# A change to a kernel

A Trainium2 kernel in Tile. Each change is traced through the code before it is run; then its result is given, and at the end why.

## The inputs

From the reference program:

~~~python
kernel_name = 'mk_seq_postln_d1_jaxref_r4_43dfb8'
~~~

The reference program's inputs, by name, type and shape:

~~~text
L0_attn_x: float32 [8, 1024, 256]
L0_attn_Wq: float32 [256, 1024]
L0_attn_bq: float32 [1024]
L0_attn_Wk: float32 [256, 1024]
L0_attn_bk: float32 [1024]
L0_attn_Wv: float32 [256, 1024]
L0_attn_bv: float32 [1024]
L0_attn_Wo: float32 [1024, 256]
L0_attn_bo: float32 [256]
L0_ffn_in_proj_w: float32 [768, 256]
L0_ffn_in_proj_b: float32 [768]
L0_ffn_out_proj_w: float32 [256, 256]
L0_ffn_out_proj_b: float32 [256]
L0_ffn_ln1_g: float32 [256]
L0_ffn_ln1_b: float32 [256]
L0_ffn_ln2_g: float32 [256]
L0_ffn_ln2_b: float32 [256]
L0_ffn_wg: float32 [256, 8]
L0_ffn_w1: float32 [8, 256, 1024]
L0_ffn_b1: float32 [8, 1024]
L0_ffn_w2: float32 [8, 1024, 256]
L0_ffn_b2: float32 [8, 256]
~~~

## The kernel

This version passes the check below. Parts that the changes do not touch are left out, as marked.

~~~python
from contextlib import ExitStack
import concourse.bass as bass
import concourse.tile as tile
from concourse import mybir
from concourse.masks import make_identity, make_upper_triangular
from concourse._compat import with_exitstack
FP = mybir.dt.float32
BF = mybir.dt.bfloat16
I32 = mybir.dt.int32
ET = mybir.EngineType
AF = mybir.ActivationFunctionType
ALU = mybir.AluOpType
AX = mybir.AxisListType
PSUM = bass.MemoryType.PSUM
P = 128
D = 256
DC = D // P
H1, C1 = 16, 64
HID = H1 * C1
L, N = 8, 1024
NT = L * N // P
NJ = N // P
E, FF = 8, 1024
FC = FF // P
CAP = L * N // E
RW = 2 * D + 1
EARLY = 2
EPS = 1e-5
MASKED = 1e30
@with_exitstack
def fused_kernel(ctx: ExitStack, tc: tile.TileContext, a: dict, out: bass.AP):
    nc = tc.nc
    const = ctx.enter_context(tc.tile_pool(name="const", bufs=1))
    small = ctx.enter_context(tc.tile_pool(name="small", bufs=4))
    ident = const.tile([P, P], FP, name="ident")
    make_identity(nc, ident)
    mhalf = const.tile([P, 1], FP, name="mhalf")
    nc.gpsimd.memset(mhalf, -0.5)
    dram = ctx.enter_context(tc.tile_pool(name="dram", bufs=1, space=bass.MemoryType.DRAM))
    x1_d = dram.tile([L * N, D], FP, name="x1_d")
    rows_d = dram.tile([L * N, RW], FP, name="rows_d")
    def norm_scalars(r):
        st = small.tile([P, 6], FP, name="st")
        nc.vector.bn_stats(out=st, in_=r)
        mv = small.tile([P, 2], FP, name="mv")
        nc.vector.bn_aggr(out=mv, in_=st)
        ve = small.tile([P, 1], FP, name="ve")
        nc.gpsimd.tensor_scalar(ve, mv[:, 1:2], EPS, None, ALU.add)
        rs = small.tile([P, 1], FP, name="rs")
        nc.gpsimd.tensor_tensor(rs, ve, mhalf, ALU.pow)
        return mv[:, 0:1], rs
    phase_a(tc, a, ident, x1_d, norm_scalars)
    late = ctx.enter_context(tc.tile_pool(name="late", bufs=1))
    keep = {
        "w12": late.tile([P, DC, E, D], FP, name="w12"),
        "acc": late.tile([P, E, D], FP, name="acc"),
        "hot": late.tile([P, E, NT], FP, name="hot"),
        "gain": late.tile([P, D], FP, name="gain"),
        "red": late.tile([P, NT], FP, name="red"),
    }
    constants(nc, late, keep)
    nc.scalar.dma_start(keep["gain"], a["ln2_g"].partition_broadcast(P))
    phase_b(tc, a, ident, x1_d, rows_d, keep, norm_scalars)
    phase_c(tc, a, ident, rows_d, keep, out)
def constants(nc, late, keep):
    def new(name, shape):
        keep[name] = late.tile(shape, FP, name=name)
        return keep[name]
    def count(name, shape, pattern, base, step):
        nc.gpsimd.iota(
            new(name, shape), pattern=pattern, base=base, channel_multiplier=step, allow_small_or_imprecise_dtypes=True
        )
    nc.gpsimd.memset(new("ones", [P, P]), 1.0)
    make_upper_triangular(nc, new("before", [P, P]), val=1.0, diag=False)
    rank = new("rank", [P, E])
# ... lines 76 to 81 left out
    count("place", [P, NT], [[P, NT]], 0, 1)
    count("column", [P, P], [[1, P]], 0, 0)
    nc.gpsimd.memset(new("quarter", [P, 1]), 0.25 * EPS)
def phase_a(tc, a, ident, x1_d, norm_scalars):
    nc = tc.nc
    G = 4
    NR = 4
    with (
        tc.tile_pool(name="aw", bufs=1) as wp,
        tc.tile_pool(name="ax", bufs=2) as xp,
        tc.tile_pool(name="ae", bufs=8) as ep,
        tc.tile_pool(name="aone", bufs=1) as op,
        tc.tile_pool(name="apair", bufs=3, space=PSUM) as pq,
        tc.tile_pool(name="aps", bufs=1, space=PSUM) as pps,
        tc.manual_schedule(),
    ):
# ... lines 98 to 100 left out
        def load(t):
            xT = xp.tile([P, DC, P], FP, name="xT")
            nc.sync.dma_start(xT, xT_d[:, :, t * P : (t + 1) * P])
            xT_of[t] = xT
        load(0)
        w, bias = {}, {}
        for n in ("k", "q", "v"):
            w[n] = wp.tile([P, DC, HID], FP, name=f"w{n}")
            nc.sync.dma_start(w[n], a[f"W{n}"].rearrange("(c p) f -> p c f", p=P))
        for n in ("k", "q"):
            bias[n] = wp.tile([P, HID], FP, name=f"b{n}")
            nc.scalar.dma_start(bias[n], a[f"b{n}"].partition_broadcast(P))
        nc.vector.tensor_scalar(bias["q"], bias["q"], C1**-0.5, None, ALU.mult)
        bv = wp.tile([P, HID // P], FP, name="bv")
        nc.scalar.dma_start(bv, a["bv"].rearrange("(c p) -> p c", p=P), allow_slow_non_contiguous=True)
        wo = wp.tile([P, HID // P, D], FP, name="wo")
        nc.sync.dma_start(wo, a["Wo"].rearrange("(c p) d -> p c d", p=P))
        bo = wp.tile([P, D], FP, name="bo")
        nc.scalar.dma_start(bo, a["bo"].partition_broadcast(P))
        sel = wp.tile([P, 4, 32], BF, name="sel")
        late = wp.tile([P, 32], BF, name="late")
        tri = ep.tile([P, 2, 512], FP, name="e")[:, 0, 0:P]
        nc.gpsimd.memset(tri, -MASKED)
        nc.gpsimd.affine_select(
            out=tri, in_=tri, pattern=[[-1, P]], compare_op=ALU.is_gt, fill=0.0, base=0, channel_multiplier=1
        )
        for u in range(4):
# ... lines 128 to 130 left out
        HH = HID // 2
        lim = {}
        for n, big in (("hi", 3e38), ("lo", -3e38)):
            lim[n] = wp.tile([P, HH], FP, name=f"lim_{n}")
            nc.vector.memset(lim[n], big)
            nc.vector.memset(lim[n].rearrange("p (h c) -> p h c", c=C1)[:, :, 0:1], -big)
        odd = wp.tile([P, 1], FP, name="odd")
        nc.vector.tensor_reduce(odd, ident.rearrange("p (t s) -> p s t", s=2)[:, 1, :], AX.X, ALU.add)
        minus = wp.tile([P, 4], FP, name="minus")
# ... lines 140 to 144 left out
        for i in range(2):
            Ls.append(wp.tile([P, 16, 4, 32], FP, name=f"L{i}"))
            R = wp.tile([P, 4, 8, C1], FP, name=f"R{i}")
            nc.gpsimd.memset(R, 0.0)
            Rs.append(R)
            V = wp.tile([P, 2, H1, 4, 32], FP, name=f"V{i}")
# ... lines 151 to 154 left out
        def preset(i):
            nc.vector.tensor_copy(Ls[i], minus[:, None, :, None].to_broadcast([P, 16, 4, 32]))
        preset(0)
        event = wp.tile([1, 1], FP, name="event")
        wait = mybir.DependencyInfo(mybir.DependencyClass.Sync, mybir.DependencyReason.DATA)
        nd = wp.tile([P, 2, HID], FP, name="nd")
        state = {}
        def proj_k(t, half):
            if half == 0:
                state["k", t] = xp.tile([P, HID], FP, name="k")
            k = state["k", t]
            cols = slice(half * 512, half * 512 + 512)
            ps = pps.tile([P, 512], FP, name="ps")
            for c in range(DC):
                nc.tensor.matmul(ps, xT_of[t][:, c, :], w["k"][:, c, cols], start=c == 0, stop=c == DC - 1)
            nc.vector.tensor_tensor(k[:, cols], ps, bias["k"][:, cols], ALU.add)
        def proj_v(t, half):
            if half == 0:
                state["vT", t] = op.tile([P, HID // P, P], FP, name="vT")
            vT = state["vT", t]
            ps = pps.tile([P, 512], FP, name="ps")
# ... lines 176 to 191 left out
        def spread_v(t, ww, part):
            src = state["vT", t].rearrange("p i (w u a b) -> p i w u a b", w=2, u=4, a=4)
            V = Vs[ww].rearrange("p j (i r) u (a b) -> p j i r u a b", r=2, a=4)
            for qd in (2 * part, 2 * part + 1):
                for aa in range(4):
                    nc.vector.tensor_copy(
                        V[32 * aa : 32 * aa + 32, qd % 2, :, qd // 2, :, aa, 0:4],
                        src[32 * qd : 32 * qd + 32, :, ww, :, aa, :],
                    )
        def proj_q(t, half):
            if half == 0:
                state["qm", t] = xp.tile([P, 2, HID], FP, name="qm")
            qm = state["qm", t]
            cols = slice(half * 512, half * 512 + 512)
            ps = pps.tile([P, 512], FP, name="ps")
            for c in range(DC):
                nc.tensor.matmul(ps, xT_of[t][:, c, :], w["q"][:, c, cols], start=c == 0, stop=c == DC - 1)
            nc.vector.scalar_tensor_tensor(
                qm[:, 0, cols], ps, C1**-0.5, bias["q"][:, cols], ALU.mult, ALU.add
            )
        def extrema(t, half):
            k = state["k", t]
            cols = slice(half * HH, half * HH + HH)
            hi = op.tile([P, HH], FP, name="hi")
            nc.vector.tensor_tensor_scan(hi, lim["hi"], k[:, cols], 0.0, ALU.min, ALU.max)
            lo = op.tile([P, HH], FP, name="lo")
            nc.vector.tensor_tensor_scan(lo, lim["lo"], k[:, cols], 0.0, ALU.max, ALU.min)
            state["hilo", t, half] = hi, lo
        def maxima(t, half):
            qm = state["qm", t]
            hi, lo = state["hilo", t, half]
            cols = slice(half * HH, half * HH + HH)
            nc.vector.tensor_tensor(hi, hi, qm[:, 0, cols], ALU.mult)
            nc.vector.tensor_tensor(lo, lo, qm[:, 0, cols], ALU.mult)
            nc.vector.tensor_tensor(qm[:, 1, cols], hi, lo, ALU.max)
        def build(t, r):
# ... lines 228 to 230 left out
            R = Rs[r % 2].rearrange("(x b s) c h i -> x b s c (h i)", b=4, s=2)
# ... lines 232 to 246 left out
        def gather(r):
            one = nc.gpsimd.memset(event, 0.0)
            for _, dma in state["moved"]:
                tc.add_manual_dep(one.ins, dma.ins.name, wait, reason="operands")
            state["ready", r % 2] = one, state["moved"]
        def scores(t, c, which):
# ... lines 253 to 255 left out
            pair = [pq.tile([P, 2, 512], FP, name="pair") for _ in range(2)]
# ... lines 257 to 271 left out
            for x, h in enumerate(heads):
                for u in range(4):
# ... lines 274 to 283 left out
                    tc.add_manual_dep(one.ins, ready.ins.name, wait, reason="operands")
# ... lines 285 to 288 left out
            for i in range(2):
                e = ep.tile([P, 2, 512], FP, name="e")
# ... lines 291 to 293 left out
        def sums(t, c, which):
            ww = c // 4
            h0 = (c % 4) * G
            ps = pps.tile([P, 512], FP, name="sum")
# ... lines 298 to 319 left out
            if which == 0:
                state["S", t, c] = xp.tile([P, 4, G, C1], FP, name="S")
            S = state["S", t, c]
# ... lines 323 to 334 left out
        def divide(t, part):
            if part == 0:
                state["att", t] = op.tile([P, HID], FP, name="att")
            att = state["att", t]
            cols = slice(part * 256, part * 256 + 256)
            nc.vector.reciprocal(att[:, cols], nd[:, 1, cols])
            nc.vector.tensor_tensor(att[:, cols], att[:, cols], nd[:, 0, cols], ALU.mult)
        def store(t):
            nc.sync.dma_start(x1_d[t * P : (t + 1) * P, :], state["x1o", t])
        def turn(t, half):
            if half == 0:
                state["attT", t] = op.tile([P, HID // P, P], FP, name="attT")
            att, attT = state["att", t], state["attT", t]
            ps = pps.tile([P, 512], FP, name="ps")
            for i in range(4):
                c = 4 * half + i
                nc.tensor.transpose(ps[:, i * P : (i + 1) * P], att[:, c * P : (c + 1) * P], ident)
            nc.scalar.copy(attT[:, 4 * half : 4 * half + 4, :], ps)
        def residual(t):
            xr = xp.tile([P, D], FP, name="xr")
            nc.sync.dma_start(xr, x_d[:, t, :])
            state["xr", t] = xr
        def residual_bias(t):
            xr = state["xr", t]
            nc.vector.tensor_tensor(xr, xr, bo, ALU.add)
        def output(t, half):
            attT = state["attT", t]
            if half == 0:
                state["po", t] = pps.tile([P, 512], FP, name="ps")
            ps = state["po", t]
            for c in range(4 * half, 4 * half + 4):
                nc.tensor.matmul(
                    ps[:, :D], attT[:, c, :], wo[:, c, :], start=c == 0, stop=c == HID // P - 1
                )
            if half == 1:
                r = op.tile([P, D], FP, name="r")
                nc.vector.tensor_tensor(r, ps[:, :D], state["xr", t], ALU.add)
                state["r", t] = r, norm_scalars(r)
        def normal(t):
            r, (mean, rs) = state["r", t]
            o = xp.tile([P, D], FP, name="x1o")
            nc.vector.tensor_scalar(o, r, mean, rs, ALU.subtract, ALU.mult)
            state["x1o", t] = o
# ... lines 378 to 381 left out
        after = {4: ("-", turn, 0), 5: ("-", turn, 1)}
# ... lines 383 to 399 left out
        def side(t, job):
            if job is None:
                return
            which, fn, *args = job
            tt = t + {"+": 1, "": 0, "-": -1, "--": -2}[which]
            if 0 <= tt < NT:
                fn(tt, *args)
# ... lines 407 to 421 left out
        before = None
        for t in range(NT + 1):
            live, more = t < NT, t + 1 < NT
            for c in range(8):
                if live:
                    scores(t, c, 2)
                if c % 2 == 1 and (live and c < 7 or more):
                    gather((c + 1) // 2 % 4)
                if before is not None:
                    sums(*before, 1)
                    before = None
                if c == 0 and more:
                    load(t + 1)
                if live and c % 2 == 0 and c < 6:
                    build(t, c // 2 + 1)
                elif c == 6 and more:
                    build(t + 1, 0)
                if c == 4 and t > 1:
                    store(t - 2)
                for job in fill_a.get(c, ()):
# ... lines 442 to 445 left out
                if live:
                    scores(t, c, 1)
                    sums(t, c, 0)
                    before = (t, c)
                for job in fill_b.get(c, ()):
                    side(t, job)
                side(t, after.get(c))
        normal(NT - 1)
        store(NT - 1)
def phase_b(tc, a, ident, x1_d, rows_d, keep, norm_scalars):
    nc = tc.nc
    HW = 64
    B = P // L
    NB = P // B
    with (
        tc.tile_pool(name="bw", bufs=1) as wp,
        tc.tile_pool(name="bgroup", bufs=2) as gp,
        tc.tile_pool(name="bx", bufs=3) as xp,
        tc.tile_pool(name="bwork", bufs=2) as kp,
        tc.tile_pool(name="bsc", bufs=2, space=PSUM) as p2,
        tc.tile_pool(name="bps", bufs=1, space=PSUM) as p1,
        tc.tile_pool(name="bfill", bufs=3, space=PSUM) as pf,
        tc.manual_schedule(),
    ):
        wi = wp.tile([P, DC, 3 * D], FP, name="wi")
        nc.scalar.dma_start(wi, a["in_wT"].rearrange("(c p) f -> p c f", p=P))
        bqk = wp.tile([P, 4], FP, name="bqk")
# ... lines 473 to 475 left out
        for n in ("in_b_v", "out_b", "ln1_g", "ln1_b", "ln2_b"):
            rows[n] = wp.tile([P, D], FP, name=f"row_{n}")
            nc.scalar.dma_start(rows[n], a[n].partition_broadcast(P))
        wout = wp.tile([P, DC, D], FP, name="wout")
        nc.sync.dma_start(wout, a["out_wT"].rearrange("(c p) f -> p c f", p=P))
        wg = wp.tile([P, DC, E], FP, name="wg")
        nc.sync.dma_start(wg, a["wg"].rearrange("(c p) e -> p c e", p=P))
        b1 = wp.tile([P, FC, E], FP, name="b1")
        nc.sync.dma_start(b1, a["b1T"].rearrange("(c p) e -> p c e", p=P))
        w12, acc = keep["w12"], keep["acc"]
        nc.gpsimd.memset(acc, 0.0)
        nc.sync.dma_start(acc[0:1].rearrange("p e d -> p (e d)"), a["b2"].rearrange("(o e) d -> o (e d)", o=1))
        rep = wp.tile([P, L, B], BF, name="rep")
        other = wp.tile([P, L, B], BF, name="other")
        nc.vector.memset(rep, 0.0)
        nc.vector.memset(other, 0.0)
        for h in range(2):
            r = slice(h * HW, h * HW + B)
            nc.vector.tensor_copy(rep[r], ident[r, None, r].to_broadcast([B, L, B]))
            nc.vector.tensor_scalar(other[r], rep[r], -1.0, MASKED, ALU.add, ALU.mult)
        G = {}
        x1_v = x1_d.rearrange("(l j p) d -> j p l d", p=P, j=NJ)
        rows_v = rows_d.rearrange("(l j p) d -> j p l d", p=P, j=NJ)
        hot_v = keep["hot"].rearrange("p e (l j) -> p j l e", j=NJ)
        red_v = keep["red"].rearrange("p (l j) -> p j l", j=NJ)
        def load_x(j):
            G["x", j] = xp.tile([P, L, D], FP, name="x")
            nc.sync.dma_start(G["x", j], x1_v[j])
        def turn_x(j, l0):
            if l0 == 0:
                G["xT", j] = wp.tile([P, DC, NB, L, B], FP, name="xT")
                G["qk", j] = gp.tile([P, DC, 2, N], FP, name="qk")
            ps = pf.tile([P, 512], FP, name="fill")
            for l in range(2):
                for c in range(DC):
                    n = 2 * l + c
                    nc.tensor.transpose(
                        ps[:, n * P : (n + 1) * P], G["x", j][:, l0 + l, c * P : (c + 1) * P], ident
                    )
            for l in range(2):
                nc.vector.tensor_copy(
                    G["xT", j][:, :, :, l0 + l, :],
                    ps[:, l * D : (l + 1) * D].rearrange("p (c b n) -> p c b n", c=DC, n=B),
                )
        def project_qk(j, c, which, half):
            xT = G["xT", j].rearrange("p c b l n -> p c (b l n)")
            cols = slice(half * 512, half * 512 + 512)
            ch = which * DC + c
            ps = pf.tile([P, 512], FP, name="fill")
            for d in range(DC):
                nc.tensor.matmul(
                    ps, wi[:, d, ch * P : (ch + 1) * P], xT[:, d, cols], start=d == 0, stop=d == DC - 1
                )
            nc.scalar.activation(
                G["qk", j][:, c, which, cols],
                ps,
                AF.Identity,
# ... lines 533 to 535 left out
        def project_v(j, b0):
            xT = G["xT", j].rearrange("p c b l n -> p c b (l n)")
            if b0 == 0:
                G["v", j] = gp.tile([P, NB, D], FP, name="v")
            ps = pf.tile([P, 512], FP, name="fill")
            for b in range(2):
                for d in range(DC):
                    nc.tensor.matmul(
                        ps[:, b * D : (b + 1) * D],
                        xT[:, d, b0 + b, :],
# ... lines 546 to 549 left out
            nc.vector.tensor_tensor(
                G["v", j][:, b0 : b0 + 2, :],
                ps.rearrange("p (b d) -> p b d", b=2),
                rows["in_b_v"][:, None, :].to_broadcast([P, 2, D]),
                ALU.add,
            )
        def scores(j, c, ib):
            qk = G["qk", j]
            sc = p2.tile([P, 2, 512], FP, name="sc")
            prs = [slice(h * HW, (h + 1) * HW) for h in range(2)]
            for h in range(2):
                nc.tensor.matmul(
                    sc[:, h, :].rearrange("p (b k) -> p b k", b=4),
                    rep[prs[h]].rearrange("p l n -> p (l n)"),
                    other[prs[h]].rearrange("p l n -> p (l n)")[:, None, :].to_broadcast([HW, 4, P]),
                    start=True,
                    stop=False,
                    skip_group_check=True,
                )
            for b in range(4):
                cols = slice((4 * ib + b) * P, (4 * ib + b + 1) * P)
                for h in range(2):
                    nc.tensor.matmul(
                        sc[:, h, b * P : (b + 1) * P],
                        qk[prs[h], c, 0, cols],
                        qk[prs[h], c, 1, cols],
                        start=False,
                        stop=b == 3,
                        skip_group_check=True,
                    )
            mx = kp.tile([P, 8], FP, name="mx")
            nc.vector.tensor_reduce(mx, sc.rearrange("p h (b k) -> p (h b) k", b=4), AX.X, ALU.max)
            nc.vector.tensor_scalar(mx, mx, -1.0, None, ALU.mult)
            s = kp.tile([P, 8, P], FP, name="s")
            sm = kp.tile([P, 8], FP, name="sm")
            return sc, mx, s, sm
        def weights(state, half):
            sc, mx, s, sm = state
            for g in range(4 * half, 4 * half + 4):
                nc.scalar.activation(
                    s[:, g, :],
                    sc[:, g // 4, (g % 4) * P : (g % 4 + 1) * P],
                    AF.Exp,
                    bias=mx[:, g : g + 1],
                    accum_out=sm[:, g : g + 1],
                )
        def normed(state):
            sc, mx, s, sm = state
            nc.vector.reciprocal(sm, sm)
            nc.vector.tensor_tensor(s, s, sm[:, :, None].to_broadcast([P, 8, P]), ALU.mult)
        def turn_s(state):
            pt, s = state[0], state[2]
            for g in range(8):
                nc.tensor.transpose(pt[:, g // 4, (g % 4) * P : (g % 4 + 1) * P], s[:, g, :], ident)
            sT = kp.tile([P, 8, P], FP, name="sT")
            nc.scalar.copy(sT, pt)
            return sT
        def weighted(j, c, ib, sT):
            if c == 0 and ib == 0:
                G["oT", j] = gp.tile([P, DC, L, P], FP, name="oT")
            ps = pf.tile([P, 512], FP, name="fill")
            for b in range(4):
                for h in range(2):
                    ch = (2 * c + h) * HW
                    nc.tensor.matmul(
                        ps[h * HW : (h + 1) * HW, b * P : (b + 1) * P],
                        G["v", j][:, 4 * ib + b, ch : ch + HW],
                        sT[:, 4 * h + b, :],
                        start=True,
                        stop=True,
                        skip_group_check=True,
                    )
            nc.scalar.copy(
                G["oT", j][:, c, :, 64 * ib : 64 * ib + 64].rearrange("p l (b n) -> p b l n", n=B),
                ps.rearrange("p (b l n) -> p b l n", b=4, n=B),
            )
        def residual(j, l0):
            xb = kp.tile([P, 2, D], FP, name="xb")
            nc.gpsimd.tensor_tensor(
                xb, G["x", j][:, l0 : l0 + 2, :], rows["out_b"][:, None, :].to_broadcast([P, 2, D]), ALU.add
            )
            return xb
        def output(j, l0):
            xb = residual(j, l0)
            ps = pf.tile([P, 512], FP, name="fill")
            for l in range(2):
                for c in range(DC):
                    nc.tensor.matmul(
                        ps[:, l * D : (l + 1) * D],
                        G["oT", j][:, c, l0 + l, :],
                        wout[:, c, :],
                        start=c == 0,
                        stop=c == DC - 1,
                    )
            r = kp.tile([P, 2, D], FP, name="r")
            nc.vector.tensor_tensor(r, ps.rearrange("p (l d) -> p l d", l=2), xb, ALU.add)
            G["r", j, l0] = r, [norm_scalars(r[:, l, :]) for l in range(2)]
        def normal(j, l0):
            r, sc = G["r", j, l0]
            yx = kp.tile([P, 2, 2 * D], FP, name="yx")
            y = yx[:, :, :D]
            G["y", j, l0] = y
            for l in range(2):
                nc.vector.tensor_scalar(y[:, l, :], r[:, l, :], sc[l][0], sc[l][1], ALU.subtract, ALU.mult)
            both = [P, 2, D]
            for n, op in (("ln1_g", ALU.mult), ("ln1_b", ALU.add)):
                nc.gpsimd.tensor_tensor(y, y, rows[n][:, None, :].to_broadcast(both), op)
            nc.gpsimd.tensor_tensor(
                yx[:, :, D:], G["x", j][:, l0 : l0 + 2, :], rows["ln2_b"][:, None, :].to_broadcast(both), ALU.add
            )
            nc.sync.dma_start(rows_v[j][:, l0 : l0 + 2, : 2 * D], yx)
        def turn_y(j, l0):
            y = G["y", j, l0]
            ps = pf.tile([P, 512], FP, name="fill")
            for l in range(2):
                for c in range(DC):
                    n = 2 * l + c
                    nc.tensor.transpose(
                        ps[:, n * P : (n + 1) * P], y[:, l, c * P : (c + 1) * P], ident
                    )
            yT = kp.tile([P, 4, P], FP, name="yT")
            nc.scalar.copy(yT, ps)
            G["yT", j, l0] = yT
        def logits(j, l0):
            yT = G["yT", j, l0]
            ps = pf.tile([P, 512], FP, name="fill")
            for l in range(2):
                for c in range(DC):
                    nc.tensor.matmul(
                        ps[:, l * E : (l + 1) * E],
                        yT[:, 2 * l + c, :],
                        wg[:, c, :],
                        start=c == 0,
                        stop=c == DC - 1,
                    )
            if l0 == 0:
                G["lg", j] = kp.tile([P, L, E], FP, name="lg")
            nc.vector.tensor_copy(
                G["lg", j][:, l0 : l0 + 2, :], ps[:, : 2 * E].rearrange("p (l e) -> p l e", l=2)
            )
        def over_experts(v):
            return v[:, :, None].to_broadcast([P, L, E])
        def exps(j):
            lg = G["lg", j]
            top = kp.tile([P, L], FP, name="top")
            nc.vector.tensor_reduce(top, lg, AX.X, ALU.max)
            nc.vector.tensor_tensor(lg, lg, over_experts(top), ALU.subtract)
            nc.scalar.activation(lg, lg, AF.Exp)
        def choice(j):
            lg = G["lg", j]
            total = kp.tile([P, L], FP, name="total")
            nc.vector.tensor_reduce(total, lg, AX.X, ALU.add)
            nc.vector.reciprocal(total, total)
            nc.vector.tensor_tensor(lg, lg, over_experts(total), ALU.mult)
            gate = kp.tile([P, L, 1], FP, name="gate")
            nc.vector.tensor_reduce(gate[:, :, 0], lg, AX.X, ALU.max)
            nc.sync.dma_start(rows_v[j][:, :, 2 * D :], gate, allow_slow_non_contiguous=True)
            rank = keep["rank"][:, None, :].to_broadcast([P, L, E])
            nc.vector.tensor_tensor(lg, lg, over_experts(gate[:, :, 0]), ALU.is_equal)
            nc.vector.tensor_tensor(lg, lg, rank, ALU.mult)
            nc.vector.tensor_reduce(red_v[:, j], lg, AX.X, ALU.max)
            nc.vector.tensor_tensor(hot_v[:, j], rank, over_experts(red_v[:, j]), ALU.is_equal)
        def load_expert(e, piece, w1=True):
            f0 = piece * 2 * P
            G["we", e, piece] = []
            for n in ("w1", "w2") if w1 else ("w2",):
                w = kp.tile([P, 2, D], FP, name=n)
                src = a["w1T" if n == "w1" else n][e, f0 : f0 + 2 * P, :]
                nc.sync.dma_start(w, src.rearrange("(c p) d -> p c d", p=P))
                G["we", e, piece].append(w)
        def expert(e, piece):
            w1, w2 = G["we", e, piece]
            if piece == 0:
                G["pw", e] = p1.tile([P, 512], FP, name="pw")
            pw = G["pw", e]
            for i in range(2):
                fc = piece * 2 + i
                for d in range(DC):
                    nc.tensor.matmul(
                        pw[:, d * D : (d + 1) * D],
                        w1[:, i, d * P : (d + 1) * P],
                        w2[:, i, :],
                        start=fc == 0 and d == 0,
                        stop=fc == FC - 1,
                        skip_group_check=True,
                    )
            expert_bias(e, piece)
            if piece == 3:
                nc.scalar.copy(w12[:, :, e, :], pw.rearrange("p (c d) -> p c d", c=DC))
            following = 4 * e + piece + 2
            if following < 4 * EARLY:
                load_expert(*divmod(following, 4))
        def expert_bias(e, piece):
            for i in range(2):
                fc = piece * 2 + i
                nc.vector.scalar_tensor_tensor(
                    acc[:, e, :], G["we", e, piece][-1][:, i, :], b1[:, fc, e : e + 1], acc[:, e, :], ALU.mult, ALU.add
                )
        def fills(j):
            o = [[], [], [], []]
            nxt, prv = j + 1, j - 1
            N = nxt < NJ
            O = prv >= 0
            X = 0 <= j < E - EARLY
            def put(part, ok, fn, *args):
                if ok:
                    o[part].append((fn, *args))
            put(0, N, turn_x, nxt, 0)
            put(0, N, turn_x, nxt, 2)
            put(0, N, turn_x, nxt, 4)
            put(0, O, output, prv, 0)
            put(0, N, turn_x, nxt, 6)
            put(0, O, output, prv, 2)
            put(0, X, expert_bias, EARLY + j, 0)
            put(0, O, normal, prv, 0)
            put(0, N, project_qk, nxt, 0, 0, 0)
            put(1, O, normal, prv, 2)
            put(1, O, turn_y, prv, 0)
            put(1, O, output, prv, 4)
            put(1, N, project_qk, nxt, 0, 0, 1)
            put(1, O, logits, prv, 0)
            put(1, O, normal, prv, 4)
            put(1, O, turn_y, prv, 2)
            put(1, X, expert_bias, EARLY + j, 1)
            put(1, N, project_v, nxt, 0)
            put(1, O, logits, prv, 2)
            put(1, N, project_qk, nxt, 0, 1, 0)
            put(2, O, turn_y, prv, 4)
            put(2, O, output, prv, 6)
            put(2, N, project_qk, nxt, 0, 1, 1)
            put(2, O, logits, prv, 4)
            put(2, O, normal, prv, 6)
            put(2, X, expert_bias, EARLY + j, 2)
            put(2, N, project_v, nxt, 2)
            put(2, N, project_qk, nxt, 1, 0, 0)
            put(2, N, project_v, nxt, 4)
            put(3, O, turn_y, prv, 6)
            put(3, N, project_qk, nxt, 1, 0, 1)
            put(3, N, project_v, nxt, 6)
            put(3, O, logits, prv, 6)
            put(3, O, exps, prv)
            put(3, X, expert_bias, EARLY + j, 3)
            put(3, N, project_qk, nxt, 1, 1, 0)
            put(3, O, choice, prv)
            put(3, N, project_qk, nxt, 1, 1, 1)
            if j == NJ - 1:
                for n in range(4):
                    for i in range(EARLY):
                        k = EARLY * n + i
                        put(n, True, expert, *divmod(k, 4))
            return o
        before = None
        for j in range(-1, NJ + 1):
            if j < 0:
                load_x(0)
                load_x(1)
            parts = fills(j)
            for n in range(4):
                work = list(parts[n])
                def some(k):
                    for _ in range(k):
                        if work and not (n == 0 and before and work[0][0] is output):
                            fn, *args = work.pop(0)
                            fn(*args)
                live = 0 <= j < NJ
                if live:
                    if j < E - EARLY:
                        load_expert(EARLY + j, n, False)
                    if j == NJ - 2 and n > 1:
                        load_expert(0, n - 2)
                    c, ib = divmod(n, 2)
# ... lines 821 to 833 left out
                if live:
                    before = j, c, ib, st
                if n == 2 and 0 <= j and j + 2 < NJ:
                    load_x(j + 2)
def phase_c(tc, a, ident, rows_d, keep, out):
    nc = tc.nc
    ST = CAP // P
    Q = 4
    NQ = NT // Q
    with (
        tc.tile_pool(name="cone", bufs=1) as op,
        tc.tile_pool(name="cwork", bufs=4) as kp,
        tc.tile_pool(name="crow", bufs=5) as gp,
        tc.tile_pool(name="cnorm", bufs=3) as np_,
        tc.tile_pool(name="cexp", bufs=3) as xp,
        tc.tile_pool(name="cp", bufs=3, space=PSUM) as pp,
        tc.tile_pool(name="cw", bufs=1, space=PSUM) as pw,
        tc.tile_pool(name="cq", bufs=4, space=PSUM) as pq,
        tc.manual_schedule(),
    ):
        hot, red, first, place = keep["hot"], keep["red"], keep["first"], keep["place"]
        flat = hot.rearrange("p e t -> p (e t)")
        def new(name, shape=(P, NT)):
            return op.tile(list(shape), FP, name=name)
        def tt(o, x, y, alu):
            nc.vector.tensor_tensor(o, x, y, alu)
        ex = {}
        def load(e):
            if e < E:
                ex[e] = [xp.tile([P, FC, D], FP, name=n) for n in ("w1", "w2")]
                for tile_, n in zip(ex[e], ("w1T", "w2")):
                    nc.sync.dma_start(tile_, a[n][e].rearrange("(c p) d -> p c d", p=P))
        def expert(e, fc):
            w1, w2 = ex[e]
            if fc == 0:
                ex["w", e] = pw.tile([P, DC * D], FP, name="pw")
# ... lines 870 to 883 left out
        def some(k):
            for _ in range(k):
                if pieces:
                    expert(*pieces.pop(0))
        for e in range(EARLY, EARLY + 3):
            load(e)
        p_in = pp.tile([P, 512], FP, name="ps")
        nc.tensor.matmul(p_in, keep["before"], flat, start=True, stop=True)
        p_tot = pp.tile([P, 512], FP, name="ps")
        nc.tensor.matmul(p_tot, keep["ones"], flat, start=True, stop=True)
        slot = new("slot")
# ... lines 895 to 906 left out
        p_over = pp.tile([P, 512], FP, name="ps")
        nc.tensor.matmul(p_over[:, :NT], keep["before"], over, start=True, stop=True)
        nc.tensor.matmul(p_over[:, NT : 2 * NT], keep["ones"], over, start=True, stop=True)
# ... lines 910 to 917 left out
        nc.vector.tensor_tensor_scan(skip, keep["ones"][:, :E], free, 0.0, ALU.mult, ALU.add)
# ... lines 919 to 932 left out
        ALL = [P, NT, E]
# ... lines 934 to 955 left out
        K, KD = 8, 2
        p_tok = pq.tile([P, 512], FP, name="pr")
        column = keep["column"]
        for k in range(NT // K):
            ts = slice(K * k, K * k + K)
            is_low = np_.tile([P, K, P], BF, name="is_low")
# ... lines 962 to 967 left out
            is_high = np_.tile([P, K, NT], BF, name="is_high")
# ... lines 969 to 974 left out
            both = np_.tile([P, K, 2, NT], BF, name="both")
# ... lines 976 to 995 left out
        token = op.tile([P, NT], I32, name="token")
# ... lines 997 to 1003 left out
        gap = op.tile([1, 1], FP, name="gap")
        def gather(q, i):
            if i == 0:
                st["g", q] = gp.tile([P, Q, RW], FP, name="g")
            t = Q * q + i
            nc.gpsimd.indirect_dma_start(
                out=st["g", q][:, i, :],
                out_offset=None,
                in_=rows_d,
                in_offset=bass.IndirectOffsetOnAxis(ap=token[:, t : t + 1], axis=0),
            )
        def turned(q, pair):
            g = st["g", q]
            pt = pp.tile([P, 512], FP, name="ps")
            for i in range(2):
                for c in range(DC):
                    n = 2 * i + c
                    nc.tensor.transpose(
                        pt[:, n * P : (n + 1) * P], g[:, 2 * pair + i, c * P : (c + 1) * P], ident
                    )
            xT = kp.tile([P, 4, P], FP, name="xT")
            nc.scalar.copy(xT, pt)
            st["xT", q, pair] = xT
        def product(q, pair):
            e = Q * q // ST
            xT = st["xT", q, pair]
            pr = pq.tile([P, 512], FP, name="pr")
# ... lines 1031 to 1049 left out
        def spread(q, k, i, row):
            turn = q + 1 + k
            if turn not in moments:
                moments[turn] = kp.tile([P, 2, Q, 2], FP, name="mv"), set()
            moments[turn][1].add(k)
            s6 = kp.tile([P, 6], FP, name="s6")
            nc.vector.bn_stats(out=s6, in_=row)
            nc.vector.bn_aggr(out=moments[turn][0][:, k, i, :], in_=s6)
        def blend(q, pair):
            g, pr = st["g", q], st["pr", q, pair]
            if pair == 0:
                st["gate", q] = kp.tile([P, Q], FP, name="gate")
                tt(st["gate", q], g[:, :, 2 * D], valid[:, Q * q : Q * q + Q], ALU.mult)
                st["z", q] = np_.tile([P, Q, D], FP, name="z")
# ... lines 1064 to 1074 left out
        def roots(turn):
            if turn in moments:
                mv, ks = moments[turn]
                mv = mv[:, min(ks) : max(ks) + 1]
                h = kp.tile([P, 2, Q], FP, name="h")[:, : len(ks)]
                nc.scalar.activation(h, mv[:, :, :, 1], AF.Sqrt, bias=keep["quarter"], scale=0.25)
                st["h", turn] = mv, h, min(ks)
        def scales(turn):
            if turn in moments:
                mv, h, k0 = st["h", turn]
                n = mv.shape[1]
                ve = kp.tile([P, 2, Q], FP, name="ve")[:, :n]
                rs = kp.tile([P, 2, Q], FP, name="rs")[:, :n]
                nm = kp.tile([P, 2, Q], FP, name="nm")[:, :n]
# ... lines 1089 to 1093 left out
                for k in range(n):
                    st["scale", k0 + k, turn - 1 - k0 - k] = rs[:, k], nm[:, k]
        def normed(k, q):
            src, dst = st["zn"[k], q], np_.tile([P, Q, D], FP, name="no"[k])
            rs, nm = st["scale", k, q]
            for i in range(Q):
                nc.scalar.activation(
                    dst[:, i, :], src[:, i, :], AF.Identity, bias=nm[:, i : i + 1], scale=rs[:, i : i + 1]
                )
            st["no"[k], q] = dst
        def join(q):
            n = st["n", q]
            tt(n, n, keep["gain"][:, None, :].to_broadcast([P, Q, D]), ALU.mult)
            tt(n, n, st["g", q][:, :, D : 2 * D], ALU.add)
            for i in range(Q):
                spread(q, 1, i, n[:, i, :])
        def scatter(q, i):
# ... lines 1111 to 1119 left out
            for others in scattered:
                tc.declare_no_dep(one.ins, others.ins, reason="rows of their own")
            scattered.append(one)
        order = [
            (gather, -2, 0),
# ... lines 1125 to 1144 left out
        for r in range(-2, NQ + 2):
            for fn, d, *args in order:
                if d is None:
                    fn(*args or (r,))
                elif 0 <= r - d < NQ:
                    if fn is normed:
                        fn(*args, r - d)
                    else:
                        fn(r - d, *args)
def kernel(**inputs):
# ... lines 1155 to 1158 left out
    at = {n[len("L0_attn_") :]: x for n, x in v.items() if n.startswith("L0_attn_")}
    ff = {n[len("L0_ffn_") :]: x for n, x in v.items() if n.startswith("L0_ffn_")}
    x = at["x"].reshape(L * N, D)
    arrays = {
# ... lines 1163 to 1165 left out
        "bo": at["bo"],
        "in_wT": ff["in_proj_w"].T,
        "in_b_qk": ff["in_proj_b"][: 2 * D],
        "in_b_v": ff["in_proj_b"][2 * D :],
        "out_wT": ff["out_proj_w"].T,
        "out_b": ff["out_proj_b"],
        "w1T": ff["w1"].transpose(0, 2, 1),
        "w2": ff["w2"],
        "b1T": ff["b1"].T,
        "b2": ff["b2"],
        **{n: ff[n] for n in ("wg", "ln1_g", "ln1_b", "ln2_g", "ln2_b")},
    }
    for n in ("q", "k", "v"):
# ... lines 1179 to 1182 left out
    aps = {
        n[len("in_") :]: nc.dram_tensor(n, w.shape, mybir.dt.from_np(w.dtype), kind="ExternalInput").ap()
        for n, w in arrays.items()
    }
    out = nc.dram_tensor("out", (L * N, D), FP, kind="ExternalOutput").ap()
    with tile.TileContext(nc) as tc:
        fused_kernel(tc, aps, out)
    r = run(nc, [arrays], core_ids=[0])
    return r.results[0]["out"].reshape(L, N, D)
~~~

## The check

Each version is built for the chip and then run in the instruction-level simulator with its race detector on. The run must end, and the outputs must be finite and agree with the reference within bounds. A version can fail by a data race, a semaphore race, a deadlock, NaN or inf, wrong values, a read of memory that it has not written, or a refusal by the build. The simulator fills memory that was never written with NaN and refuses most reads of bytes that still belong to an earlier tile. Tile gives a tile its slot at its first write; tiles of one tag take their slots in the order in which the code first writes them, while other ready work may be reordered; a deadlock over slots is found when the kernel is built. The race detector takes semaphore waits and drains, with what follows from them, as order. Queue order serves between TensorE's matmuls and transposes, except in the row-tile case below; on another engine it does not order a compute instruction's write after an earlier compute instruction's read, whatever the distance. It also counts as data races, when nothing orders them, two engines on one PSUM bank and 32-partition quadrant, reads included; two matmuls from different row tiles of one tiling mode into one bank and quadrant; and two Pool instructions in which different Q7 cores both read or both write the same 16 partitions, the cores being counted from each operand's start partition. A wait on an engine's compute instruction covers its earlier compute instructions. Most reads of SBUF or PSUM bytes last written under another tensor's name are refused, padding included.

## Change 1, to the kernel above

~~~diff
--- before.py
+++ after.py
@@ -39,14 +39,15 @@
     dram = ctx.enter_context(tc.tile_pool(name="dram", bufs=1, space=bass.MemoryType.DRAM))
     x1_d = dram.tile([L * N, D], FP, name="x1_d")
     rows_d = dram.tile([L * N, RW], FP, name="rows_d")
-    def norm_scalars(r):
+    def norm_scalars(r, rs=None):
         st = small.tile([P, 6], FP, name="st")
         nc.vector.bn_stats(out=st, in_=r)
         mv = small.tile([P, 2], FP, name="mv")
         nc.vector.bn_aggr(out=mv, in_=st)
         ve = small.tile([P, 1], FP, name="ve")
         nc.gpsimd.tensor_scalar(ve, mv[:, 1:2], EPS, None, ALU.add)
-        rs = small.tile([P, 1], FP, name="rs")
+        if rs is None:
+            rs = small.tile([P, 1], FP, name="rs")
         nc.gpsimd.tensor_tensor(rs, ve, mhalf, ALU.pow)
         return mv[:, 0:1], rs
     phase_a(tc, a, ident, x1_d, norm_scalars)
@@ -476,8 +477,14 @@
         for n in ("in_b_v", "out_b", "ln1_g", "ln1_b", "ln2_b"):
             rows[n] = wp.tile([P, D], FP, name=f"row_{n}")
             nc.scalar.dma_start(rows[n], a[n].partition_broadcast(P))
-        wout = wp.tile([P, DC, D], FP, name="wout")
-        nc.sync.dma_start(wout, a["out_wT"].rearrange("(c p) f -> p c f", p=P))
+        wout = wp.tile([P, DC, D + E], FP, name="wout")
+        nc.sync.dma_start(wout[:, :, :D], a["out_wT"].rearrange("(c p) f -> p c f", p=P))
+        outw = wp.tile([P, DC, D], FP, name="outw")
+        nc.sync.dma_start(outw, a["out_w"].rearrange("(c p) f -> p c f", p=P))
+        cols = {}
+        for n in ("ln1_g", "ln1_b", "out_b"):
+            cols[n] = wp.tile([P, DC], FP, name=f"col_{n}")
+            nc.scalar.dma_start(cols[n], a[n].rearrange("(c p) -> p c", p=P), allow_slow_non_contiguous=True)
         wg = wp.tile([P, DC, E], FP, name="wg")
         nc.sync.dma_start(wg, a["wg"].rearrange("(c p) e -> p c e", p=P))
         b1 = wp.tile([P, FC, E], FP, name="b1")
@@ -498,6 +505,43 @@
         rows_v = rows_d.rearrange("(l j p) d -> j p l d", p=P, j=NJ)
         hot_v = keep["hot"].rearrange("p e (l j) -> p j l e", j=NJ)
         red_v = keep["red"].rearrange("p (l j) -> p j l", j=NJ)
+        ww = wp.tile([P, DC, 3, E], FP, name="ww")
+        wrow = wp.tile([P, 2, E], FP, name="wrow")
+        def column(n):
+            return cols[n][:, :, None].to_broadcast([P, DC, E])
+        def center():
+            w = ww[:, :, 0, :]
+            nc.vector.tensor_tensor(w, wg, column("ln1_g"), ALU.mult)
+            ps = pf.tile([P, 512], FP, name="fill")
+            for c in range(DC):
+                nc.tensor.matmul(ps[:, :E], keep["ones"], w[:, c, :], start=c == 0, stop=c == DC - 1)
+            mean = wp.tile([P, E], FP, name="mean")
+            nc.vector.tensor_scalar(mean, ps[:, :E], 1.0 / D, None, ALU.mult)
+            nc.vector.tensor_tensor(w, w, mean[:, None, :].to_broadcast([P, DC, E]), ALU.subtract)
+            nc.vector.tensor_tensor(ww[:, :, 1, :], w, column("out_b"), ALU.mult)
+            nc.vector.tensor_tensor(ww[:, :, 2, :], wg, column("ln1_b"), ALU.mult)
+        def beside():
+            ps = pf.tile([P, 512], FP, name="fill")
+            for k in range(DC):
+                for c in range(DC):
+                    nc.tensor.matmul(
+                        ps[:, k * E : (k + 1) * E],
+                        outw[:, c, k * P : (k + 1) * P],
+                        ww[:, c, 0, :],
+                        start=c == 0,
+                        stop=c == DC - 1,
+                    )
+            sums = ps[:, DC * E : (DC + 2) * E]
+            for c in range(DC):
+                nc.tensor.matmul(
+                    sums,
+                    keep["ones"],
+                    ww[:, c, 1:, :].rearrange("p k e -> p (k e)"),
+                    start=c == 0,
+                    stop=c == DC - 1,
+                )
+            nc.vector.tensor_copy(wout[:, :, D:], ps[:, : DC * E].rearrange("p (k e) -> p k e", k=DC))
+            nc.vector.tensor_copy(wrow, sums.rearrange("p (k e) -> p k e", k=2))
         def load_x(j):
             G["x", j] = xp.tile([P, L, D], FP, name="x")
             nc.sync.dma_start(G["x", j], x1_v[j])
@@ -512,6 +556,9 @@
                     nc.tensor.transpose(
                         ps[:, n * P : (n + 1) * P], G["x", j][:, l0 + l, c * P : (c + 1) * P], ident
                     )
+            xl = kp.tile([P, 4, P], FP, name="xl")
+            nc.scalar.copy(xl, ps)
+            G["xl", j, l0] = xl
             for l in range(2):
                 nc.vector.tensor_copy(
                     G["xT", j][:, :, :, l0 + l, :],
@@ -629,26 +676,45 @@
                 xb, G["x", j][:, l0 : l0 + 2, :], rows["out_b"][:, None, :].to_broadcast([P, 2, D]), ALU.add
             )
             return xb
-        def output(j, l0):
-            xb = residual(j, l0)
+        def logits_x(j, l0):
+            if l0 == 0:
+                G["lg", j] = gp.tile([P, L, E], FP, name="lg")
             ps = pf.tile([P, 512], FP, name="fill")
             for l in range(2):
                 for c in range(DC):
                     nc.tensor.matmul(
-                        ps[:, l * D : (l + 1) * D],
-                        G["oT", j][:, c, l0 + l, :],
-                        wout[:, c, :],
+                        ps[:, l * E : (l + 1) * E],
+                        G["xl", j, l0][:, 2 * l + c, :],
+                        ww[:, c, 0, :],
                         start=c == 0,
                         stop=c == DC - 1,
                     )
-            r = kp.tile([P, 2, D], FP, name="r")
-            nc.vector.tensor_tensor(r, ps.rearrange("p (l d) -> p l d", l=2), xb, ALU.add)
-            G["r", j, l0] = r, [norm_scalars(r[:, l, :]) for l in range(2)]
+            nc.vector.tensor_tensor(
+                G["lg", j][:, l0 : l0 + 2, :],
+                ps[:, : 2 * E].rearrange("p (l e) -> p l e", l=2),
+                wrow[:, 0:1, :].to_broadcast([P, 2, E]),
+                ALU.add,
+            )
+        def output(j, l):
+            if l == 0:
+                G["rs", j] = gp.tile([P, L], FP, name="rs")
+            if l % 2 == 0:
+                G["r", j, l] = kp.tile([P, 2, D], FP, name="r"), residual(j, l), []
+            r, xb, scalars = G["r", j, l - l % 2]
+            r, xb = r[:, l % 2, :], xb[:, l % 2, :]
+            ps = pf.tile([P, 512], FP, name="fill")
+            for c in range(DC):
+                nc.tensor.matmul(
+                    ps[:, : D + E], G["oT", j][:, c, l, :], wout[:, c, :], start=c == 0, stop=c == DC - 1
+                )
+            nc.vector.tensor_tensor(r, ps[:, :D], xb, ALU.add)
+            lg = G["lg", j][:, l, :]
+            nc.vector.tensor_tensor(lg, ps[:, D : D + E], lg, ALU.add)
+            scalars.append(norm_scalars(r, G["rs", j][:, l : l + 1]))
         def normal(j, l0):
-            r, sc = G["r", j, l0]
+            r, _, sc = G["r", j, l0]
             yx = kp.tile([P, 2, 2 * D], FP, name="yx")
             y = yx[:, :, :D]
-            G["y", j, l0] = y
             for l in range(2):
                 nc.vector.tensor_scalar(y[:, l, :], r[:, l, :], sc[l][0], sc[l][1], ALU.subtract, ALU.mult)
             both = [P, 2, D]
@@ -658,39 +724,12 @@
                 yx[:, :, D:], G["x", j][:, l0 : l0 + 2, :], rows["ln2_b"][:, None, :].to_broadcast(both), ALU.add
             )
             nc.sync.dma_start(rows_v[j][:, l0 : l0 + 2, : 2 * D], yx)
-        def turn_y(j, l0):
-            y = G["y", j, l0]
-            ps = pf.tile([P, 512], FP, name="fill")
-            for l in range(2):
-                for c in range(DC):
-                    n = 2 * l + c
-                    nc.tensor.transpose(
-                        ps[:, n * P : (n + 1) * P], y[:, l, c * P : (c + 1) * P], ident
-                    )
-            yT = kp.tile([P, 4, P], FP, name="yT")
-            nc.scalar.copy(yT, ps)
-            G["yT", j, l0] = yT
-        def logits(j, l0):
-            yT = G["yT", j, l0]
-            ps = pf.tile([P, 512], FP, name="fill")
-            for l in range(2):
-                for c in range(DC):
-                    nc.tensor.matmul(
-                        ps[:, l * E : (l + 1) * E],
-                        yT[:, 2 * l + c, :],
-                        wg[:, c, :],
-                        start=c == 0,
-                        stop=c == DC - 1,
-                    )
-            if l0 == 0:
-                G["lg", j] = kp.tile([P, L, E], FP, name="lg")
-            nc.vector.tensor_copy(
-                G["lg", j][:, l0 : l0 + 2, :], ps[:, : 2 * E].rearrange("p (l e) -> p l e", l=2)
-            )
         def over_experts(v):
             return v[:, :, None].to_broadcast([P, L, E])
         def exps(j):
             lg = G["lg", j]
+            nc.vector.tensor_tensor(lg, lg, over_experts(G["rs", j]), ALU.mult)
+            nc.vector.tensor_tensor(lg, lg, wrow[:, None, 1, :].to_broadcast([P, L, E]), ALU.add)
             top = kp.tile([P, L], FP, name="top")
             nc.vector.tensor_reduce(top, lg, AX.X, ALU.max)
             nc.vector.tensor_tensor(lg, lg, over_experts(top), ALU.subtract)
@@ -754,43 +793,47 @@
             def put(part, ok, fn, *args):
                 if ok:
                     o[part].append((fn, *args))
+            last = not N and not X and not 0 <= j < NJ
+            put(0, j < 0, center)
             put(0, N, turn_x, nxt, 0)
             put(0, N, turn_x, nxt, 2)
+            put(0, j < 0, beside)
+            put(0, N, logits_x, nxt, 0)
             put(0, N, turn_x, nxt, 4)
+            put(0, N, logits_x, nxt, 2)
             put(0, O, output, prv, 0)
             put(0, N, turn_x, nxt, 6)
-            put(0, O, output, prv, 2)
+            put(0, O, output, prv, 1)
+            put(0, N, logits_x, nxt, 4)
             put(0, X, expert_bias, EARLY + j, 0)
             put(0, O, normal, prv, 0)
             put(0, N, project_qk, nxt, 0, 0, 0)
+            put(0, N, logits_x, nxt, 6)
+            put(0, O, output, prv, 2)
+            put(1, O, output, prv, 3)
+            put(1, N, project_qk, nxt, 0, 0, 1)
             put(1, O, normal, prv, 2)
-            put(1, O, turn_y, prv, 0)
             put(1, O, output, prv, 4)
-            put(1, N, project_qk, nxt, 0, 0, 1)
-            put(1, O, logits, prv, 0)
-            put(1, O, normal, prv, 4)
-            put(1, O, turn_y, prv, 2)
             put(1, X, expert_bias, EARLY + j, 1)
             put(1, N, project_v, nxt, 0)
-            put(1, O, logits, prv, 2)
+            put(1, O, output, prv, 5)
             put(1, N, project_qk, nxt, 0, 1, 0)
-            put(2, O, turn_y, prv, 4)
+            put(1, O, normal, prv, 4)
             put(2, O, output, prv, 6)
             put(2, N, project_qk, nxt, 0, 1, 1)
-            put(2, O, logits, prv, 4)
-            put(2, O, normal, prv, 6)
+            put(2, O, output, prv, 7)
             put(2, X, expert_bias, EARLY + j, 2)
             put(2, N, project_v, nxt, 2)
+            put(2, O and not last, normal, prv, 6)
             put(2, N, project_qk, nxt, 1, 0, 0)
             put(2, N, project_v, nxt, 4)
-            put(3, O, turn_y, prv, 6)
+            put(3, O, exps, prv)
             put(3, N, project_qk, nxt, 1, 0, 1)
             put(3, N, project_v, nxt, 6)
-            put(3, O, logits, prv, 6)
-            put(3, O, exps, prv)
             put(3, X, expert_bias, EARLY + j, 3)
+            put(3, O, choice, prv)
+            put(3, last, normal, prv, 6)
             put(3, N, project_qk, nxt, 1, 1, 0)
-            put(3, O, choice, prv)
             put(3, N, project_qk, nxt, 1, 1, 1)
             if j == NJ - 1:
                 for n in range(4):
@@ -1168,6 +1211,7 @@
         "in_b_qk": ff["in_proj_b"][: 2 * D],
         "in_b_v": ff["in_proj_b"][2 * D :],
         "out_wT": ff["out_proj_w"].T,
+        "out_w": ff["out_proj_w"],
         "out_b": ff["out_proj_b"],
         "w1T": ff["w1"].transpose(0, 2, 1),
         "w2": ff["w2"],
~~~

### Trace

1. The diff, hunk by hunk.
 - `norm_scalars` gains a destination `rs`. Phase A still uses the `small` pool.
 - `wout` grows to `[P, DC, D + E]`. `outw`, `cols`, `ww`, `wrow` and `mean` are new in `bw` (bufs=1).
 - `center` and `beside` are new. Each takes one `fill` PSUM tile (pool `bfill`, bufs=3, one bank each).
 - `turn_x` also copies its PSUM into `xl` (pool `bwork`, bufs=2).
 - `logits_x` is new. It writes `lg`, now in `gp` (pool `bgroup`, bufs=2).
 - `output` now handles one row block `l`. It adds into `lg` and writes `rs` in `gp`.
 - `turn_y` and the old `logits` are removed. `exps` scales by `rs` and adds `wrow[1]`.
 - `fills` is reordered, with a flag `last`.
 - The host adds `out_w`.

2. Does the algebra hold? The old logit is rs·(r − mean)·(g∘wg) + b·wg. `center` forms w = g∘wg minus its column mean over D (`1.0 / D` times the ones-matmul sum over both chunks). Then r·w equals (r − mean)·(g∘wg). With r = x + out_b + o·out_wT, the x part comes from `logits_x`, out_b from `wrow[:, 0]`, and the o part from `wout[:, k, D:]`. That last part is the sum over d of out_w[d, k]·w[d, e]. The code has `outw[:, c, k * P : (k + 1) * P]` as lhsT with d on the partitions, so it is right. `exps` multiplies by rs and adds `wrow[:, None, 1, :]`. The values agree apart from rounding.

3. PSUM use in `beside`: columns 0:8, 8:16 and 16:32 of one bank, in three groups run one after another. Each `start` clears the bank's bits, not its data (the Trainium skill, PSUM page), and every earlier group is already complete. Nothing is lost. `output` writes `ps[:, : D + E]`, 264 fp32 = 1056 bytes, which is inside one 2 KiB bank. The new VectorE instructions each read at most one PSUM tensor.

4. Who writes the new operands before they are read? At j=-1 part 0 holds `center`, `turn_x(0,0)`, `turn_x(0,2)`, `beside`, `logits_x(0,0)`. So `ww[:, :, 0]` is written before `beside`, and `wrow` before the first `logits_x`. `keep["ones"]` is set by the memset in `constants`. The first `output` comes at j=1, after `wout[:, :, D:]` is written. These reads are covered.

5. `xl` has two slots. In a step the order is `turn_x` 0, `turn_x` 2, `logits_x` 0, `turn_x` 4, `logits_x` 2, `turn_x` 6, `logits_x` 4, `logits_x` 6. `turn_x` 4 takes the slot of xl0, whose reader `logits_x` 0 was issued before it. `turn_x` 6 takes xl2's slot after `logits_x` 2. At most two are live, so this tag closes.

6. `r` and `xb` have two slots in `kp`. Outputs 0 and 1 fill pair 0, outputs 2 and 3 fill pair 2, and `normal(prv, 0)` precedes `output` 4. `normal(prv, 2)` in part 1 precedes `output` 4 as well, so pair 6 in part 2 also finds its slot. `mv` in `small` has 4 slots. Outputs 4 and 5 reuse those of 0 and 1 after `normal` 0, and 6 and 7 reuse those of 2 and 3 after `normal` 2. `rs` in `gp` is allocated in `output(j, 0)` and last read in the same step, so two slots suffice.

7. `lg` in `gp`, two slots: how many are live at once? `G["lg", j] = gp.tile([P, L, E], FP, name="lg")` runs in `logits_x(j, 0)`, and `put(0, N, logits_x, nxt, 0)` places it in step j−1. The last readers are `exps(j)` and `choice(j)`, which step j+1 places in part 3 as `prv`. By step:
 - Step −1: `logits_x(0, ·)` first writes lg0, slot A.
 - Step 0: `logits_x(1, ·)` first writes lg1, slot B. prv=−1, so O is false and nothing consumes lg0.
 - Step 1, part 0: `logits_x(2, 0)` first writes lg2. Slot A still belongs to lg0, whose accesses in `output(0, 0..7)`, `exps(0)` and `choice(0)` all come later in code order. Slot B belongs to lg1, needed until step 2.

8. Can `some` alter that order? It only does `work.pop(0)`, and its sole guard holds back work whose head is `output`. The part-0 list for j=1 is turn_x(2,0), turn_x(2,2), logits_x(2,0), turn_x(2,4), logits_x(2,2), output(0,0). No interleaving of the calls to `some` puts `output(0, 0)`, let alone `choice(0)` of part 3, ahead of `logits_x(2, 0)`. The left-out lines around the calls can only change how many entries are popped at a time.

9. Could the scheduler run ready work past the stalled write? Suppose it may. `logits_x(2, 0)` has its matmuls in a `fill` tile, and the VectorE add that empties it targets lg2, so it cannot run before lg0 is released. That `fill` bank stays held. `logits_x(2, 2)` holds a second, since its add writes the same unplaced lg2. `turn_x(2, 4)`, `output(0, 0)`, `turn_x(2, 6)` and `output(0, 1)` can pass through the third. Then `logits_x(2, 4)` takes the third and stalls too. `bfill` has three slots, and tiles of a tag are first written in code order. `project_qk(2, 0, 0, 0)`, next on the tag after it, finds no bank, and `output(0, 2)` behind it finds none either. `output(0, 2)` must run before `exps(0)` and `choice(0)` can finish and release lg0. The cycle closes: lg2 waits for lg0's release, which waits for `output(0, 2..7)`, which waits for a `fill` bank, which waits for lg2. With code order kept under `manual_schedule`, it closes earlier, at the first add in VectorE's stream.

10. The old code made `lg` in `logits(prv, 0)` and finished it in the same step, so two slots were ample. Moving the first write two steps ahead of `choice` made three overlapping lifetimes.

11. Remaining places. `G["x", j]` lifetimes are unchanged: `normal(prv, 6)` moved late applies only at j=NJ, when no load follows. Growth in SBUF is a few KiB (`outw` 2 KiB; `xl` replaces `yT`), and the total cannot be formed. `cols` loads carry `allow_slow_non_contiguous=True`. Lines of `project_qk`, `project_v` and `scores` are partly left out, but nothing above rests on them.

12. Weighing: no race or unwritten read was found, and the algebra holds. The slot cycle on `lg` at j=1 is certain on every schedule, with or without reordering, and it is met when the kernel is built, before any value exists. The forecast is a deadlock over slots.

Verdict before the run: it deadlocks (chance of passing: 3 in 100).

### Result

The version deadlocked.

~~~text
DeadlockException: Deadlock detected!
Tile lg_70519 (needed by I-70525, InstTensorTensor from kernel.py::692) is waiting for a slot of tag 'lg' (without tag= or offset=, a tile's tag is its name) of pool 'bgroup' (bufs=2); all of that tag's slots are held by lg_70064, lg_70212.
Tile fill_70561 (needed by I-70562, InstMatmult from kernel.py::707) is waiting for a slot of tag 'fill' (without tag= or offset=, a tile's tag is its name) of pool 'bfill' (bufs=3); all of that tag's slots are held by fill_70520, fill_70542, fill_70551.
If the tiles on a line above must be live at the same time, raise bufs= for their tag or give some of them another tag.
  line 1232, in kernel: with tile.TileContext(nc) as tc:
~~~

## Trying a fix

Steps 7 to 9 found it: `lg_70519` waits while `lg_70064` and `lg_70212` hold both `bgroup` slots, and the three held `fill` slots follow from that wait. Three logits tiles overlap, so three slots are needed; tripling all of `bgroup` would also triple its large tiles.

~~~diff
--- before.py
+++ after.py
@@ -679,5 +679,5 @@
         def logits_x(j, l0):
             if l0 == 0:
-                G["lg", j] = gp.tile([P, L, E], FP, name="lg")
+                G["lg", j] = wp.tile([P, L, E], FP, name=f"lg{j % 3}")
             ps = pf.tile([P, 512], FP, name="fill")
             for l in range(2):
~~~

Three names in the one-buffer pool `bw` give three slots. The fourth tile, lg3, is first written in step 2, after `choice(0)` in step 1, so each reuse has its release earlier in code order. The tile takes 256 bytes per partition, 768 against 512 before, which should fit. Hidden risks are the rounding of the rearranged logits, which could flip an expert choice, and a slot or space fault beyond the first stall. Chance of passing: 86 in 100.

The patched version passed the check.

The run confirms that three slots for `lg` let the kernel build, race-free and in agreement with the reference, so step 2's algebra holds within the bounds; the patched version was not run on a chip. The patch cures the fault for the check. It keeps the whole change and gives up 256 bytes per partition. No further place to mend shows in the printed lines.

## Why change 1 failed

The rule that decides the case is given with the check: first writes of one tag keep code order, and a tile gets its slot at its first write. That two slots cannot hold three overlapping lifetimes follows from the code. Before the change these lines were safe because `logits(prv, 0)` made the tile in the same step in which `choice(prv)` last read it.

On a chip. The build stops while the instructions are being ordered, so no program exists and nothing reaches a chip.

The trace in hindsight. The forecast was right. Step 7 decided it, by laying the first write of `lg` in step j−1 against its last reads in step j+1; step 8 closed the escape through `work.pop(0)`, and though it touched left-out lines it did not rest on them. Step 9 offered two routes, one on a supposition about reordering and one with code order kept. The message, with the spacing of its ids, likely fits the closing sentence, "at the first add in VectorE's stream", with `output(0, 0)` already lacking a bank. The longer route, in which `output(0, 0)` and `output(0, 1)` pass, was conditional and is likely not what happened. The deadlock itself left the algebra of step 2 untested; the patched version shares those lines and agreed with the reference.

To carry over. When a tile's first write is moved into an earlier software-pipeline step than its last read, count how many tiles of that tag are live at the new first write and compare the count with the pool's bufs.
